# A change to a kernel

A Trainium2 kernel in Tile for eight cores. Each change is traced through the code before it is run; then its result is given, and at the end why.

## The inputs

From the reference program:

~~~python
kernel_name = 'mk_seq_postln_d1_jaxref_r4_d491ce'
~~~

The reference program's inputs, by name, type and shape, before any split over the cores:

~~~text
L0_attn_x: bfloat16 [2, 2048, 256]
L0_attn_Wq_w: bfloat16 [256, 256]
L0_attn_Wq_b: bfloat16 [256]
L0_attn_Wk_w: bfloat16 [256, 256]
L0_attn_Wk_b: bfloat16 [256]
L0_attn_Wv_w: bfloat16 [256, 256]
L0_attn_Wv_b: bfloat16 [256]
L0_attn_convq_w: bfloat16 [256, 256, 3]
L0_attn_convq_b: bfloat16 [256]
L0_attn_convk_w: bfloat16 [256, 256, 3]
L0_attn_convk_b: bfloat16 [256]
L0_attn_qproj_w: bfloat16 [256, 512]
L0_attn_qproj_b: bfloat16 [256]
L0_attn_kproj_w: bfloat16 [256, 512]
L0_attn_kproj_b: bfloat16 [256]
L0_attn_tau1_w: bfloat16 [512, 1, 3]
L0_attn_tau1_b: bfloat16 [512]
L0_attn_tau2_w: bfloat16 [16, 512, 1]
L0_attn_tau2_b: bfloat16 [16]
L0_attn_del1_w: bfloat16 [512, 1, 3]
L0_attn_del1_b: bfloat16 [512]
L0_attn_del2_w: bfloat16 [16, 512, 1]
L0_attn_del2_b: bfloat16 [16]
L0_attn_out_w: bfloat16 [256, 256]
L0_attn_out_b: bfloat16 [256]
L0_ffn_weight: bfloat16 [256, 256]
L0_ffn_bias: bfloat16 [256]
L0_ffn_delta_w: bfloat16 [256, 8]
L0_ffn_delta_act: bfloat16 [1]
~~~

## The kernel

This version passes the check below. Parts that the changes do not touch are left out, as marked.

~~~python
from concourse import mybir
import concourse.bass as bass
f32 = mybir.dt.float32
bf16 = mybir.dt.bfloat16
i32 = mybir.dt.int32
ACT = mybir.ActivationFunctionType
ALU = mybir.AluOpType
AX = mybir.AxisListType
L, D = 2048, 256
GROUPS = [list(range(8))]
UQ = 256
NU = 16
# ... lines 13 to 23 left out
def kernel(tc, ins, outs):
    nc = tc.nc
    I = {k.replace("L0_attn_", "").replace("L0_ffn_", "f_"): v for k, v in ins.items()}
# ... lines 27 to 29 left out
    a_ = nc.snap(pid // 4)
    g_ = nc.snap(pid % 4)
    dr = nc.dram_tensor("gates", [8, 32, 512], bf16)
    with tc.tile_pool(name="sb", bufs=1) as sb, tc.tile_pool(
        name="wk", bufs=2
    ) as wk, tc.tile_pool(name="ps", bufs=1, space=bass.MemoryType.PSUM) as ps:
        def psA(shape, dt=f32):
            return ps.tile(shape, dt, name="psA", tag="A", bufs=2)
        def psB(shape, dt=f32):
            return ps.tile(shape, dt, name="psB", tag="B", bufs=3)
        def psO(shape, dt=f32):
            return ps.tile(shape, dt, name="psO", tag="O", bufs=1)
        wd = sb.tile([128, 2, 2, 6], bf16, name="wd")
        for k, n in enumerate(("tau1_w", "del1_w")):
            (nc.sync, nc.scalar)[k].dma_start(
                out=wd[:, k], in_=I[n].rearrange("(cc p par) one j -> p cc (par one j)", cc=2, p=128)
            )
        x_sb = sb.tile([128, 16, 256], bf16, name="x_sb")
        for q, e in enumerate((nc.sync, nc.scalar, nc.sync, nc.scalar)):
            e.dma_start(
                out=x_sb[:, 4 * q : 4 * q + 4, :],
                in_=x[0, 512 * q : 512 * q + 512, :].rearrange("(n p) c -> p n c", p=128),
# ... lines 52 to 59 stand in the diff
                out=C_sb[n][:], in_=I["conv%s_w" % n].rearrange("(oc p) i j -> p oc (i j)", p=128)
            )
        for n in ("k", "q"):
            W_sb[n] = sb.tile([128, 2, 256], bf16, name="W_" + n)
            nc.sync.dma_start(
                out=W_sb[n][:], in_=I["W%s_w" % n].rearrange("(ic p) c -> p ic c", p=128)
# ... lines 66 to 77 stand in the diff
                out=b1[:, 4 * k : 4 * k + 4].rearrange("p (cc par) -> p cc par", cc=2),
                in_=I[n].rearrange("(cc p par) -> p cc par", cc=2, p=128),
            )
        Wt2 = sb.tile([32, 512], bf16, name="Wt2")
        nc.gpsimd.dma_start(out=Wt2[0:16, :], in_=I["tau2_w"].rearrange("h c one -> h (c one)"))
        nc.gpsimd.dma_start(out=Wt2[16:32, :], in_=I["del2_w"].rearrange("h c one -> h (c one)"))
        b2 = sb.tile([32, 1], bf16, name="b2")
        nc.gpsimd.dma_start(out=b2[0:16, :], in_=I["tau2_b"].rearrange("(h one) -> h one", one=1))
        nc.gpsimd.dma_start(out=b2[16:32, :], in_=I["del2_b"].rearrange("(h one) -> h one", one=1))
# ... lines 87 to 129 left out
        with tc.manual_schedule(engines={E.PE, E.Activation, E.DVE, E.Pool}):
            warm = psO([128, 512])
            def dummies(n, t, first=True):
                for _ in range(n):
                    nc.tensor.matmul(
                        t[:, 256:512], lhsT=zero[:, 0:128], rhs=zero[:, 0:256],
                        start=first, stop=True, skip_group_check=True,
                    )
            gdum = sb.tile([1, 1], bf16, name="gdum")
            nc.scalar.activation(gdum[:], zero[0:1, 0:1], ACT.Gelu)
            dummies(14, warm)
            xT = sb.tile([128, 2, 2052], bf16, name="xT")
            nc.vector.memset(xT[:, :, 0:2], 0.0)
            nc.vector.memset(xT[:, :, 2050:2052], 0.0)
            QX = sb.tile([128, 2, 2048], bf16, name="QX")
            KX = sb.tile([128, 2, 2048], bf16, name="KX")
# ... lines 146 to 152 stand in the diff
                nc.vector.memset(cb[n][:], 0.0)
            for b in (32, 96):
                nc.vector.memset(cb["q"][b : b + 16], 1.0)
                nc.vector.memset(cb["q"][b : b + 1], 0.0)
# ... lines 157 to 167 stand in the diff
                    for cc in range(2):
                        nc.tensor.transpose(
                            pt[:, cc, 128 * n : 128 * n + 128],
                            x_sb[:, 4 * g4 + n, 128 * cc : 128 * cc + 128],
                            ident[:],
# ... lines 173 to 182 stand in the diff
            nc.vector.tensor_copy(b1f[:], b1[:])
# ... lines 184 to 190 stand in the diff
                    nc.tensor.matmul(
                        pd[:], lhsT=dg[:, 3 * i + j, :], rhs=xo[:, (i // 2) % 2, j : j + 512],
                        start=(j == 0), stop=(j == 2),
                    )
                return pd
            def conv_ew(i, e):
                acc = sb.tile([128, 512], f32, name="acc%d" % i)
                cc = (i // 2) % 2
                e.tensor_scalar(acc[:], xo[:, cc, 0:512], wdf[:, 3 * i : 3 * i + 1], None, op0=ALU.mult)
                for j in (1, 2):
                    e.scalar_tensor_tensor(
                        acc[:], xo[:, cc, j : j + 512], wdf[:, 3 * i + j : 3 * i + j + 1], acc[:],
                        op0=ALU.mult, op1=ALU.add,
                    )
                return acc
            def gelu(i, t):
                nc.scalar.activation(gl[:, i, :], t[:], ACT.Gelu, bias=b1f[:, i : i + 1])
# ... lines 208 to 239 stand in the diff
                pb_ = psB([128, 2, 3, 64])
                for qk, n in enumerate(("q", "k")):
                    hs = slice(64 * qk, 64 * qk + 64)
                    for j in range(3):
                        for oc in range(2):
                            nc.tensor.matmul(
                                pb_[:, qk, j, :],
                                lhsT=C_sb[n][:, oc, ic * 384 + j : ic * 384 + 384 : 3],
                                rhs=PT[:, 2 + oc, hs],
# ... lines 249 to 258 left out
            def foldA(cc):
                pa_ = psB([128, 2, 192])
                for qk, n in enumerate(("q", "k")):
                    k = 0
                    for ic in range(2):
                        for bt in (Bh, Bl):
                            nc.tensor.matmul(
                                pa_[:, qk, :], lhsT=W_sb[n][:, ic, 128 * cc : 128 * cc + 128],
                                rhs=bt[:, ic, qk].rearrange("p j h -> p (j h)"),
                                start=(k == 0), stop=(k == 3),
                            )
                            k += 1
                nc.vector.tensor_copy(Ah[:, cc].rearrange("p a j h -> p a (j h)"), pa_[:])
                nc.vector.tensor_tensor(
# ... lines 273 to 305 stand in the diff
                bt_, pbias = bqk[n]
                pbz = psB([128, 4])
                for j in range(3):
                    k = 0
                    for ic in range(2):
                        for bt in (Bh, Bl):
                            for half in range(2):
                                nc.tensor.matmul(
                                    pbz[64 * half : 64 * half + 64, j : j + 1], lhsT=bt[:, ic, qk, j, :],
                                    rhs=bt_[:, 0, ic : ic + 1], start=(k == 0), stop=(k == 3),
                                )
                            k += 1
                for oc in range(2):
                    for half in range(2):
                        nc.tensor.matmul(
                            pbz[64 * half : 64 * half + 64, 3:4], lhsT=PT[:, 2 + oc, 64 * qk : 64 * qk + 64],
                            rhs=bt_[:, 1, oc : oc + 1], start=(oc == 0), stop=(oc == 1),
                        )
                bc = sb.tile([128, 5], f32, name="bc_" + n)
                nc.vector.tensor_copy(bc[:, 0:4], pbz[:])
                nc.vector.tensor_copy(bc[:, 4:5], pbias[:])
# ... lines 327 to 373 stand in the diff
                    src = pk[half][:] if pool == "B" else pk[:, half]
                    if half == half_ev:
# ... lines 376 to 432 stand in the diff
                    nc.tensor.transpose(pt[:, cc, :], Wv_sb[:, 128 * cc : 128 * cc + 128], ident[0:64, 0:64])
                nc.scalar.copy(WvT[:], pt[:])
            def vproj(hf):
                pv = psB([128, 8, 64])
                for n in range(8):
                    for cc in range(2):
                        t0 = 2 + 128 * (8 * hf + n)
                        nc.tensor.matmul(
                            pv[:, n, :], lhsT=xT[:, cc, t0 : t0 + 128], rhs=WvT[:, cc, :],
                            start=(cc == 0), stop=(cc == 1),
                        )
# ... lines 444 to 463 stand in the diff
                for oc in range(2):
                    nc.tensor.transpose(pt[:, oc, :], ow_sb[:, oc, 128 * ch : 128 * ch + 128], ident[:])
                nc.scalar.copy(owT[:, ch, :].rearrange("p (a b) -> p a b", a=2), pt[:])
            obf = sb.tile([128, 256], f32, name="obf")
            xres = sb.tile([128, 4, 256], f32, name="xres")
            def resid():
                pob = psB([128, 256])
                for r in range(2):
                    nc.tensor.matmul(
                        pob[:], lhsT=bv_sb[:, r : r + 1].to_broadcast([128, 128]), rhs=owT[:, r, :],
# ... lines 474 to 481 left out
            rscb = sb.tile([128, 17], f32, name="rscb")
            wmul = sb.tile([128, 16], f32, name="wmul")
            fwf = sb.tile([128, 512], f32, name="fwf")
            def scales():
                nc.scalar.activation(sca[:, 0:16].rearrange("p (a b) -> p a b", a=2), dw_sb[:], ACT.Tanh, scale=4.0)
                nc.scalar.activation(sca[:, 16:17], da_sb[:], ACT.Tanh, scale=4.0)
                nc.scalar.activation(scb[:], sca[:], ACT.Exp, scale=0.34657359027997264)
                nc.scalar.activation(rscb[:], sca[:], ACT.Exp, scale=-0.34657359027997264)
                nc.gpsimd.tensor_scalar(wmul[:], scb[:, 0:16], scb[:, 16:17], None, op0=ALU.mult)
                nc.gpsimd.tensor_copy(fwf[:], fw_sb[:].rearrange("p a b -> p (a b)"))
            def quantise(dst, src, nb, inv_extra, mul_extra, e, sfx):
                am = wk.tile([128, nb], f32, name="am" + sfx)
# ... lines 494 to 519 stand in the diff
                )
                e.tensor_scalar(mg[:], mg[:], 1.0, 6291456.0, op0=ALU.max, op1=ALU.mult)
                e.tensor_tensor(xs[:], xs[:], mg[:], op=ALU.add)
                e.tensor_tensor(xs[:], xs[:], mg[:], op=ALU.subtract)
                e.tensor_tensor(
                    dst.rearrange("p (b k) -> p b k", k=32), xs[:].rearrange("p (b k) -> p b k", k=32),
                    pw[:].unsqueeze(2).to_broadcast([128, nb, 32]), op=ALU.mult,
                )
            fwq = sb.tile([128, 2, 256], bf16, name="fwq")
            fwT = sb.tile([128, 2, 256], bf16, name="fwT")
            wq = quantise(
                fwq[:].rearrange("p a b -> p (a b)"), fwf[:], 16, rscb[:, 0:16], wmul[:], nc.gpsimd, "w"
            )
            def fwt(dc):
                pt = psB([128, 2, 128], bf16)
                for oc in range(2):
                    nc.tensor.transpose(pt[:, oc, :], fwq[:, oc, 128 * dc : 128 * dc + 128], ident[:])
# ... lines 537 to 546 stand in the diff
                b = 64 * hh
                tl = psA([128, 1024])
                for c in range(2):
                    k0 = 1024 * kh + 512 * c
                    nc.tensor.matmul(
# ... lines 552 to 560 stand in the diff
            def mpath(u):
                qs, p = divmod(u, 2)
                q0 = UQ * qs
                mn = mneg[u % 2]
                pm = psB([128, 256])
                for qt in range(2):
                    nc.tensor.matmul(
                        pm[:, 128 * qt : 128 * qt + 128], lhsT=mn[:, qt, :], rhs=ident[:], start=True, stop=True
                    )
                for hh in range(2):
# ... lines 571 to 599 stand in the diff
                if s == 0:
                    Osb["ps", u] = psO([128, UQ])
                po = Osb["ps", u][:]
                for c in range(2):
                    for kk in range(2):
                        for hh in range(2):
                            kt = 4 * s + 2 * c + kk
                            q4 = 2 * hh + kk
                            nc.tensor.matmul(
                                po[32 * q4 : 32 * q4 + 32, :], lhsT=VX[:, kt, 2 * p + hh, :],
                                rhs=Pt[j, c, hh][:, kk, :], start=(kt < 2), stop=(kt >= 14),
                                skip_group_check=True,
                            )
                if s == 3:
                    ob = wk.tile([128, UQ], bf16, name="Osb", bufs=3)
                    nc.scalar.copy(ob[:], po)
                    Osb["sb", u] = ob
            snd = {}
            def norm(u):
# ... lines 619 to 630 left out
                nc.vector.tensor_tensor(
                    snd[qb][:, 2 * h : 2 * h + 2, 32 * p : 32 * p + 32].rearrange("q t (h d) -> q t h d", h=2),
                    pn[:, :, 0:32].rearrange("q t (h d) -> q t h d", h=2),
                    rl[:].unsqueeze(3).to_broadcast([128, 2, 2, 16]), op=ALU.mult,
                )
                if p == 1:
                    (nc.vector if u == 15 else nc.gpsimd).tensor_copy(
                        snd[qb][:, 4 + 2 * h : 4 + 2 * h + 2, :], snd[qb][:, 2 * h : 2 * h + 2, :]
                    )
# ... lines 640 to 645 stand in the diff
                nc.gpsimd.tensor_scalar(rs[:], ag[:, 1:2], 1e-5, None, op0=ALU.add)
                nc.gpsimd.tensor_tensor(rs[:], rs[:], mhalf[:], op=ALU.pow)
                return ag, rs
            def post(qb):
                e = nc.vector if qb == 3 else nc.gpsimd
                rc = wk.tile([128, 8, 64], bf16, name="rc")
# ... lines 652 to 655 left out
                    )
                    c_.wait_inc(rv, inc, acquire=[rc[:]])
                own = wk.tile([128, 256], bf16, name="own")
# ... lines 659 to 698 stand in the diff
                with tc.collective(replica_groups=GROUPS, shared_outs=[ev[:]], sems=1) as c_:
                    (rv,) = c_.sems
# ... lines 701 to 707 left out
            todo = {}
            def at(step, f, *args):
                todo.setdefault(step, []).append((f, args))
            def chain(step, gen):
# ... lines 712 to 764 stand in the diff
~~~

## The check

Each version is built for the chip and then run in the instruction-level simulator with its race detector on. The run must end, and the outputs must be finite and agree with the reference within bounds. A version can fail by a data race, a semaphore race, a deadlock, NaN or inf, wrong values, a read of memory that it has not written, or a refusal by the build. The simulator fills memory that was never written with NaN and refuses most reads of bytes that still belong to an earlier tile. Tile gives a tile its slot at its first write; tiles of one tag take their slots in the order in which the code first writes them, while other ready work may be reordered; a deadlock over slots is found when the kernel is built.

## Change 1, to the kernel above

~~~diff
--- before.py
+++ after.py
@@ -52,8 +52,6 @@
             )
         C_sb, W_sb = {}, {}
         P_sb = sb.tile([128, 512], bf16, name="P_sb")
-        nc.scalar.dma_start(out=P_sb[64:128, :], in_=I["kproj_w"][:, :])
-        nc.scalar.dma_start(out=P_sb[0:64, :], in_=I["qproj_w"][:, :])
         for n, e in (("k", nc.sync), ("q", nc.scalar)):
             C_sb[n] = sb.tile([128, 2, 768], bf16, name="C_" + n)
             e.dma_start(
@@ -66,12 +64,14 @@
             )
         ident = sb.tile([128, 128], bf16, name="ident")
         zero = sb.tile([128, 512], bf16, name="zero")
+        nc.vector.memset(ident[:], 1.0)
         nc.vector.memset(zero[:], 0.0)
-        nc.vector.memset(ident[:], 1.0)
         nc.gpsimd.affine_select(
             out=ident[:], in_=ident[:], compare_op=ALU.is_equal, fill=0.0, base=0,
             pattern=[[-1, 128]], channel_multiplier=1,
         )
+        nc.gpsimd.dma_start(out=P_sb[64:128, :], in_=I["kproj_w"][:, :])
+        nc.gpsimd.dma_start(out=P_sb[0:64, :], in_=I["qproj_w"][:, :])
         b1 = sb.tile([128, 8], bf16, name="b1")
         for k, n in enumerate(("tau1_b", "del1_b")):
             nc.gpsimd.dma_start(
@@ -146,7 +146,7 @@
             scl = sb.tile([32, 1], f32, name="scl")
             nc.vector.memset(scl[:], 0.5)
             nc.vector.memset(scl[0:16, :], 0.125)
-            W2T = sb.tile([128, 8, 32], bf16, name="W2T")
+            W2T = sb.tile([128, 8, 128], bf16, name="W2T")
             nc.vector.memset(W2T[:], 0.0)
             cb = {n: sb.tile([128, 1], f32, name="cb_" + n) for n in "qk"}
             for n in "qk":
@@ -157,11 +157,35 @@
                 nc.vector.memset(cb["k"][b : b + 1], 1.0)
             sel = sb.tile([128, 4, 2, 2, 128], bf16, name="sel")
             nc.gpsimd.memset(sel[:], 0.0)
+            selD = sb.tile([128, 2, 128], bf16, name="selD")
+            nc.gpsimd.memset(selD[:], 0.0)
+            dl = sb.tile([128, 2, 512], bf16, name="dl")
+            nc.gpsimd.memset(dl[:], 0.0)
+            mneg = [sb.tile([128, 2, 128], bf16, name="mneg%d" % i) for i in range(2)]
+            for t in mneg:
+                nc.gpsimd.memset(t[:], 0.0)
+            mhalf = sb.tile([128, 1], f32, name="mhalf")
+            nc.gpsimd.memset(mhalf[:], -0.5)
+            selN = sb.tile([128, 34], bf16, name="selN")
+            nc.gpsimd.memset(selN[:], 0.0)
+            VX = sb.tile([128, 16, 4, 32], bf16, name="VX")
+            nc.gpsimd.memset(VX[:], 1.0)
+            for q4 in range(4):
+                hh = q4 // 2
+                rows = slice(32 * q4, 32 * q4 + 32)
+                for c0, w, off in ((16 * hh, 16, 0), (32 + hh, 1, 16)):
+                    nc.gpsimd.affine_select(
+                        out=selN[rows, c0 : c0 + w], in_=selN[rows, c0 : c0 + w],
+                        compare_op=ALU.not_equal, fill=1.0, base=-off,
+                        pattern=[[-1, w]], channel_multiplier=1,
+                    )
             dg = sb.tile([128, 18, 128], bf16, name="dg")
             wdf = sb.tile([128, 24], f32, name="wdf")
             nc.vector.tensor_copy(wdf[:], wd[:].rearrange("p a b c -> p (a b c)"))
-            for i in range(18):
-                nc.vector.tensor_scalar(dg[:, i, :], ident[:], wdf[:, i : i + 1], None, op0=ALU.mult)
+            def diag(i0, i1):
+                for i in range(i0, i1):
+                    nc.vector.tensor_scalar(dg[:, i, :], ident[:], wdf[:, i : i + 1], None, op0=ALU.mult)
+            diag(0, 9)
             for g4 in range(4):
                 pt = psB([128, 2, 512], bf16)
                 for n in range(4):
@@ -173,10 +197,11 @@
                         )
                 dst = xT[:, :, 2 + 512 * g4 : 2 + 512 * g4 + 512]
                 dummies(2, warm)
-                if g4 != 1:
+                if g4 % 2:
                     nc.scalar.copy(dst, pt[:])
                 else:
                     nc.vector.tensor_copy(dst, pt[:])
+                    diag(9 if g4 == 0 else 14, 14 if g4 == 0 else 18)
             xo = sb.tile([128, 2, 514], bf16, name="xo")
             nc.vector.tensor_copy(xo[:], xT[:, :, bass.ds(g_ * 512 + 1, 514)])
             b1f = sb.tile([128, 8], f32, name="b1f")
@@ -184,7 +209,7 @@
             b2h = sb.tile([32, 1], f32, name="b2h")
             nc.vector.tensor_scalar(b2h[:], b2[:], 0.5, None, op0=ALU.mult)
             gl = sb.tile([128, 8, 512], bf16, name="gl")
-            pg = psO([32, 512])
+            pg = psO([128, 512])
             def conv_pe(i):
                 pd = psA([128, 512])
                 for j in range(3):
@@ -208,32 +233,19 @@
             def w2(i, first, last):
                 nc.tensor.matmul(pg[:], lhsT=W2T[:, i, :], rhs=gl[:, i, :], start=first, stop=last)
             c6 = conv_ew(6, nc.vector)
-            pt = psB([128, 4, 32], bf16)
+            PT = sb.tile([128, 4, 128], bf16, name="PT")
+            ptP = psB([128, 4, 128], bf16)
+            for k in range(4):
+                nc.tensor.transpose(ptP[:, k, :], P_sb[:, 128 * k : 128 * k + 128], ident[:])
+            ptW = psB([128, 4, 32], bf16)
             for i in range(4):
                 cc, par = i // 2, i % 2
                 nc.tensor.transpose(
-                    pt[:, i, :], Wt2[:, cc * 256 + par : cc * 256 + 256 : 2], ident[0:32, 0:32]
-                )
-            nc.vector.tensor_copy(W2T[:, 0:4, 0:16], pt[:, :, 0:16])
-            nc.vector.tensor_copy(W2T[:, 4:8, 16:32], pt[:, :, 16:32])
-            PT = sb.tile([128, 4, 128], bf16, name="PT")
-            pt = psB([128, 4, 128], bf16)
-            for k in range(4):
-                nc.tensor.transpose(pt[:, k, :], P_sb[:, 128 * k : 128 * k + 128], ident[:])
-            c7 = conv_ew(7, nc.vector)
-            nc.vector.tensor_copy(PT[:], pt[:])
-            gelu(0, conv_pe(0))
-            gelu(1, conv_pe(1))
-            gelu(2, conv_pe(2))
-            w2(0, True, False)
-            gelu(3, conv_pe(3))
-            gelu(6, c6)
-            w2(1, False, False)
-            gelu(4, conv_pe(4))
-            w2(2, False, False)
-            gelu(5, conv_pe(5))
-            w2(3, False, False)
-            gelu(7, c7)
+                    ptW[:, i, :], Wt2[:, cc * 256 + par : cc * 256 + 256 : 2], ident[0:32, 0:32]
+                )
+            nc.scalar.copy(PT[:], ptP[:])
+            nc.scalar.copy(W2T[:, 0:4, 0:16], ptW[:, :, 0:16])
+            nc.scalar.copy(W2T[:, 4:8, 16:32], ptW[:, :, 16:32])
             Bh = sb.tile([128, 2, 2, 3, 64], bf16, name="Bh")
             Bl = sb.tile([128, 2, 2, 3, 64], bf16, name="Bl")
             def foldB(ic):
@@ -273,33 +285,56 @@
                     Al[:, cc].rearrange("p a j h -> p a (j h)"), pa_[:],
                     Ah[:, cc].rearrange("p a j h -> p a (j h)"), op=ALU.subtract,
                 )
+            gelu(0, conv_pe(0))
+            gelu(1, conv_pe(1))
             foldB(0)
-            for i in (6, 4, 5, 7):
-                w2(i, False, i == 7)
+            c7 = conv_ew(7, nc.vector)
+            gelu(2, conv_pe(2))
+            gelu(3, conv_pe(3))
             foldB(1)
-            foldA(0)
-            foldA(1)
+            gelu(6, c6)
+            gelu(4, conv_pe(4))
+            gelu(5, conv_pe(5))
+            gelu(7, c7)
+            for k, i in enumerate((0, 1, 2, 3, 6, 4, 5, 7)):
+                w2(i, k == 0, k == 7)
             tg = sb.tile([32, 512], f32, name="tg")
-            nc.scalar.activation(tg[:], pg[:], ACT.Tanh, bias=b2h[:], scale=0.5)
+            nc.scalar.activation(tg[:], pg[0:32, :], ACT.Tanh, bias=b2h[:], scale=0.5)
             td = sb.tile([32, 512], bf16, name="td")
             nc.vector.tensor_scalar(td[:], tg[:], scl[:], scl[:], op0=ALU.mult, op1=ALU.add)
             with tc.collective(replica_groups=GROUPS, shared_outs=[dr[:]], sems=1) as cc_:
                 (recv,) = cc_.sems
                 inc = cc_.remote_dma_broadcast_einops(dr[:], td[:], remote_sem=recv, repeat="R p f -> S R p f")
                 cc_.wait_inc(recv, inc, acquire=[dr[:]])
-            tb = sb.tile([128, 2, 512], bf16, name="tb")
-            for pair in range(2):
+            tb = sb.tile([128, 4, 256], bf16, name="tb")
+            def tbload(c, half, e):
+                src = dr[bass.ds(a_ * 4 + c, 1), bass.ds(g_ * 4, 4), 256 * half : 256 * half + 256]
+                e.dma_start(
+                    out=tb[64 * half : 64 * half + 64, c, :],
+                    in_=src.rearrange("one h t -> (one h) t").unsqueeze(1).to_broadcast([4, 16, 256]),
+                )
+            for half, e in ((0, nc.sync), (1, nc.gpsimd)):
+                tbload(0, half, e)
+                src = dr.rearrange("(a pr hf) h t -> a hf pr h t", a=2, hf=2)[
+                    bass.ds(a_, 1), half, :, bass.ds(g_ * 4 + 16, 4), :
+                ]
+                e.dma_start(
+                    out=dl[64 * half : 64 * half + 4], in_=src.rearrange("one pr h t -> (one h) pr t")
+                )
+            for c in range(1, 4):
                 for half in range(2):
-                    src = dr[bass.ds(a_ * 4 + (2 * pair + half), 1), bass.ds(g_ * 4, 4), :]
-                    (nc.sync, nc.gpsimd)[half].dma_start(
-                        out=tb[64 * half : 64 * half + 64, pair, :],
-                        in_=src.rearrange("one h t -> (one h) t").unsqueeze(1).to_broadcast([4, 16, 512]),
-                    )
+                    tbload(c, half, nc.sync)
+            foldA(0)
+            foldA(1)
             for s, r0 in ((2, 0), (2, 16), (3, 48), (0, 0), (0, 48), (1, 16)):
                 nc.vector.tensor_copy(
                     sel[:, s].rearrange("q a p (hh r) -> q (a p) hh r", hh=2)[:, :, :, r0 : r0 + 16],
                     ident[:].rearrange("q (ap hh d) -> q ap hh d", hh=2, d=16),
                 )
+            nc.vector.tensor_tensor(
+                selD[:].rearrange("q p (hh r) -> q (p hh) r", hh=2)[:, :, 33], ident[:, 0:4], ident[:, 64:68],
+                op=ALU.add,
+            )
             btot, bed = {}, {}
             def biases(n):
                 qk = "qk".index(n)
@@ -327,47 +362,48 @@
                 tot = sb.tile([128, 1], f32, name="btot_" + n)
                 nc.vector.tensor_reduce(tot[:], bc[:], axis=AX.X, op=ALU.add)
                 btot[n], bed[n] = tot, bc
-            hi = {n: sb.tile([128, 2, 512], bf16, name="hi_" + n) for n in "qk"}
-            lo = {n: sb.tile([128, 2, 512], bf16, name="lo_" + n) for n in "qk"}
-            qp = sb.tile([128, 2, 512], f32, name="qp")
-            def project(n, pair, ccs=(0, 1), pp=None):
+            hi = {"k": sb.tile([128, 2, 512], bf16, name="hi_k"), "q": sb.tile([128, 4, 256], bf16, name="hi_q")}
+            lo = {"k": sb.tile([128, 2, 512], bf16, name="lo_k"), "q": sb.tile([128, 4, 256], bf16, name="lo_q")}
+            qp = sb.tile([128, 4, 256], f32, name="qp")
+            qf = sb.tile([128, 4, 256], f32, name="qf")
+            def project(n, c):
                 qk = "qk".index(n)
-                if pp is None:
-                    pp = psB([128, 512])
-                k = 6 * ccs[0]
-                for cc in ccs:
+                w = 512 if n == "k" else 256
+                pp = psB([128, w])
+                k = 0
+                for cc in range(2):
                     for at in (Ah, Al):
                         for j in range(3):
                             for half in range(2):
-                                t0 = 512 * (2 * pair + half) + j + 1
+                                t0 = 2 * w * c + w * half + j + 1
                                 nc.tensor.matmul(
                                     pp[64 * half : 64 * half + 64, :], lhsT=at[:, cc, qk, j, :],
-                                    rhs=xT[:, cc, t0 : t0 + 512], start=(k == 0), stop=(k == 11),
+                                    rhs=xT[:, cc, t0 : t0 + w], start=(k == 0), stop=(k == 11),
                                 )
                             k += 1
-                return pp
-            def edge(n, pair, pp):
-                if pair == 0:
+                        yield pp
+                if c == 0:
                     nc.vector.tensor_tensor(pp[0:64, 0:1], pp[0:64, 0:1], bed[n][0:64, 0:1], op=ALU.subtract)
+                elif c == (1 if n == "k" else 3):
+                    nc.vector.tensor_tensor(
+                        pp[64:128, w - 1 : w], pp[64:128, w - 1 : w], bed[n][64:128, 2:3], op=ALU.subtract
+                    )
+                if n == "k":
+                    nc.scalar.activation(hi["k"][:, c], pp[:], ACT.Identity, bias=btot["k"][:])
+                    nc.vector.scalar_tensor_tensor(
+                        lo["k"][:, c], pp[:], btot["k"][:], hi["k"][:, c], op0=ALU.add, op1=ALU.subtract
+                    )
                 else:
-                    nc.vector.tensor_tensor(
-                        pp[64:128, 511:512], pp[64:128, 511:512], bed[n][64:128, 2:3], op=ALU.subtract
-                    )
-            def kpieces(pair, pp):
-                edge("k", pair, pp)
-                nc.scalar.activation(hi["k"][:, pair], pp[:], ACT.Identity, bias=btot["k"][:])
-                nc.vector.scalar_tensor_tensor(
-                    lo["k"][:, pair], pp[:], btot["k"][:], hi["k"][:, pair], op0=ALU.add, op1=ALU.subtract
-                )
+                    nc.scalar.activation(qp[:, c], pp[:], ACT.Identity, bias=btot["q"][:])
             def krep(pair, p, pool, half_ev):
                 pk = [psB([128, 512]) for _ in range(2)] if pool == "B" else psA([128, 2, 512])
-                for m, t in enumerate((hi, lo)):
+                for m, (w, t) in enumerate(((sel[:, 2, :, p, :], hi["k"]), (sel[:, 3, :, p, :], lo["k"]), (None, dl))):
                     for half in range(2):
                         hb = slice(64 * half, 64 * half + 64)
                         nc.tensor.matmul(
                             pk[half][:] if pool == "B" else pk[:, half],
-                            lhsT=sel[hb, 2 + m, half, p, :], rhs=t["k"][hb, pair],
-                            start=(m == 0), stop=(m == 1),
+                            lhsT=selD[hb, p, :] if w is None else w[hb, half, :], rhs=t[hb, pair],
+                            start=(m == 0), stop=(m == 2),
                         )
                 for half in range(2):
                     dst = KX[:, p, 1024 * pair + 512 * half : 1024 * pair + 512 * half + 512]
@@ -376,57 +412,36 @@
                         nc.vector.tensor_scalar(dst, src, cb["k"][:], None, op0=ALU.add)
                     else:
                         nc.scalar.activation(dst, src, ACT.Identity, bias=cb["k"][:])
-            def kdelta(pair):
-                for p in range(2):
-                    for hh in range(2):
-                        src = dr[bass.ds(a_ * 4 + 2 * pair, 2), bass.ds(g_ * 4 + (16 + 2 * p + hh), 1), :]
-                        (nc.sync, nc.gpsimd)[p if pair == 0 else 0].dma_start(
-                            out=KX[64 * hh + 33 : 64 * hh + 34, p, 1024 * pair : 1024 * pair + 1024],
-                            in_=src.rearrange("r one t -> one r t"),
-                        )
-            qf = sb.tile([128, 2, 512], f32, name="qf")
-            def qsplit(pair, ch, e):
-                cs = slice(256 * ch, 256 * ch + 256)
-                e.tensor_tensor(qf[:, pair, cs], qp[:, pair, cs], tb[:, pair, cs], op=ALU.mult)
-                nc.scalar.copy(hi["q"][:, pair, cs], qf[:, pair, cs])
-                e.tensor_tensor(lo["q"][:, pair, cs], qf[:, pair, cs], hi["q"][:, pair, cs], op=ALU.subtract)
-            def qrep(pair, ch):
-                cs = slice(256 * ch, 256 * ch + 256)
+            def qsplit(c, e):
+                e.tensor_tensor(qf[:, c], qp[:, c], tb[:, c], op=ALU.mult)
+                nc.scalar.copy(hi["q"][:, c], qf[:, c])
+                e.tensor_tensor(lo["q"][:, c], qf[:, c], hi["q"][:, c], op=ALU.subtract)
+            def qrep(c):
                 for p in range(2):
                     pq = psB([128, 2, 256])
                     for half in range(2):
                         for m, t in enumerate((hi, lo)):
                             nc.tensor.matmul(
-                                pq[:, half], lhsT=sel[:, m, half, p, :], rhs=t["q"][:, pair, cs],
+                                pq[:, half], lhsT=sel[:, m, half, p, :], rhs=t["q"][:, c],
                                 start=(m == 0), stop=(m == 1),
                             )
-                    dst = QX[:, p, 1024 * pair : 1024 * pair + 1024].rearrange("q (a b) -> q a b", a=2)[:, :, cs]
-                    nc.scalar.activation(dst, pq[:], ACT.Identity, bias=cb["q"][:])
-            pk0 = project("k", 0)
+                    nc.scalar.activation(
+                        QX[:, p, 512 * c : 512 * c + 512].rearrange("q (a b) -> q a b", a=2), pq[:],
+                        ACT.Identity, bias=cb["q"][:],
+                    )
+            def drain(g):
+                for _ in g:
+                    pass
             biases("k")
-            kpieces(0, pk0)
-            pq0 = project("q", 0)
+            biases("q")
+            drain(project("k", 0))
+            drain(project("q", 0))
             krep(0, 0, "A", 1)
             krep(0, 1, "A", 1)
-            kdelta(0)
-            biases("q")
-            edge("q", 0, pq0)
-            nc.scalar.activation(qp[:, 0], pq0[:], ACT.Identity, bias=btot["q"][:])
-            pk1 = project("k", 1, (0,))
-            qsplit(0, 0, nc.vector)
-            qrep(0, 0)
-            project("k", 1, (1,), pk1)
+            qsplit(0, nc.vector)
+            qrep(0)
             late_loads()
-            mneg = [sb.tile([128, 2, 128], bf16, name="mneg%d" % i) for i in range(2)]
-            for t in mneg:
-                nc.gpsimd.memset(t[:], 0.0)
-            VX = sb.tile([128, 16, 4, 32], bf16, name="VX")
-            nc.gpsimd.memset(VX[:], 1.0)
             WvT = sb.tile([128, 2, 64], bf16, name="WvT")
-            mhalf = sb.tile([128, 1], f32, name="mhalf")
-            nc.gpsimd.memset(mhalf[:], -0.5)
-            selN = sb.tile([128, 34], bf16, name="selN")
-            nc.gpsimd.memset(selN[:], 0.0)
             def wvt():
                 pt = psB([128, 2, 64], bf16)
                 for cc in range(2):
@@ -444,20 +459,6 @@
                 nc.scalar.copy(
                     VX[:, 8 * hf : 8 * hf + 8, :, 0:16], pv[:].rearrange("p n (h d) -> p n h d", h=4)
                 )
-            def q1():
-                pq1 = project("q", 1)
-                edge("q", 1, pq1)
-                nc.scalar.activation(qp[:, 1], pq1[:], ACT.Identity, bias=btot["q"][:])
-            def selectors():
-                for q4 in range(4):
-                    hh = q4 // 2
-                    rows = slice(32 * q4, 32 * q4 + 32)
-                    for c0, w, off in ((16 * hh, 16, 0), (32 + hh, 1, 16)):
-                        nc.gpsimd.affine_select(
-                            out=selN[rows, c0 : c0 + w], in_=selN[rows, c0 : c0 + w],
-                            compare_op=ALU.not_equal, fill=1.0, base=-off,
-                            pattern=[[-1, w]], channel_multiplier=1,
-                        )
             owT = sb.tile([128, 2, 256], bf16, name="owT")
             def owt(ch):
                 pt = psB([128, 2, 128], bf16)
@@ -494,26 +495,29 @@
                 s3 = src.rearrange("p (b k) -> p b k", k=32)
                 nc.vector.tensor_reduce(am[:], s3, axis=AX.X, op=ALU.max, apply_absolute_value=True)
                 e.tensor_scalar(am[:], am[:], 1e-30, None, op0=ALU.max)
+                yield 2
                 pw = wk.tile([128, nb], f32, name="pw" + sfx)
                 nc.vector.tensor_scalar(
                     pw[:].bitcast(i32), am[:].bitcast(i32), 0x7F800000, None, op0=ALU.bitwise_and
                 )
+                yield 1
                 iv = wk.tile([128, nb], f32, name="iv" + sfx)
                 nc.vector.reciprocal(iv[:], pw[:])
                 if len(inv_extra.shape) == 2 and inv_extra.shape[1] == 1:
                     e.tensor_scalar(iv[:], iv[:], inv_extra, 4.0, op0=ALU.mult, op1=ALU.mult)
                 else:
-                    nc.vector.scalar_tensor_tensor(iv[:], iv[:], 4.0, inv_extra, op0=ALU.mult, op1=ALU.mult)
-                if mul_extra is not None:
-                    e.tensor_tensor(pw[:], pw[:], mul_extra, op=ALU.mult)
-                e.tensor_scalar(pw[:], pw[:], 0.25, None, op0=ALU.mult)
+                    e.tensor_tensor(iv[:], iv[:], inv_extra, op=ALU.mult)
+                    e.tensor_scalar(iv[:], iv[:], 4.0, None, op0=ALU.mult)
                 xs = wk.tile([128, nb * 32], f32, name="xs" + sfx)
                 e.tensor_tensor(
                     xs[:].rearrange("p (b k) -> p b k", k=32), s3,
                     iv[:].unsqueeze(2).to_broadcast([128, nb, 32]), op=ALU.mult,
                 )
                 e.tensor_scalar(xs[:], xs[:], 6.0, -6.0, op0=ALU.min, op1=ALU.max)
-                yield
+                if mul_extra is not None:
+                    e.tensor_tensor(pw[:], pw[:], mul_extra, op=ALU.mult)
+                e.tensor_scalar(pw[:], pw[:], 0.25, None, op0=ALU.mult)
+                yield 4
                 mg = wk.tile([128, nb * 32], f32, name="mg" + sfx)
                 nc.vector.tensor_scalar(
                     mg[:].bitcast(i32), xs[:].bitcast(i32), 0x7F800000, None, op0=ALU.bitwise_and
@@ -537,10 +541,9 @@
                 nc.scalar.copy(fwT[:, dc, :].rearrange("p (a b) -> p a b", a=2), pt[:])
             Osb = {}
             def SA(i, hh):
-                u, s = divmod(i, 4)
+                u, qt, kh = order[i]
                 qs, p = divmod(u, 2)
-                qt, kh = divmod(s, 2) if u else (s % 2, s // 2)
-                if s == 0 and hh == 0:
+                if ("mx", u) not in Osb:
                     Osb["mx", u] = wk.tile([128, 2, 2, 2], f32, name="mx", bufs=3)
                 mx = Osb["mx", u]
                 q0 = UQ * qs + 128 * qt
@@ -552,9 +555,8 @@
                         tl[:, 512 * c : 512 * c + 512], lhsT=QX[b : b + 64, p, q0 : q0 + 128],
                         rhs=KX[b : b + 64, p, k0 : k0 + 512], start=True, stop=True,
                     )
-                    yield
                 nc.vector.tensor_reduce(mx[:, qt, hh, kh : kh + 1], tl[:], axis=AX.X, op=ALU.max)
-                if s == 3 and hh == 1:
+                if i == final[u] and hh == 1:
                     nc.vector.tensor_reduce(
                         mneg[u % 2][:, :, 32:128:64], mx[:], axis=AX.X, op=ALU.max, negate=True
                     )
@@ -571,29 +573,24 @@
                     r = 64 * hh + 32
                     nc.scalar.copy(QX[r : r + 1, p, q0 : q0 + UQ], pm[r : r + 1, :])
             Pt = {}
-            def SB(j, hh):
+            def SB(j, hhs):
                 u, s = divmod(j, 4)
                 qs, p = divmod(u, 2)
                 q0 = UQ * qs
-                b = 64 * hh
                 for c in range(2):
-                    tl = psB([128, 2, UQ])
+                    tl = {hh: psB([128, 2, UQ]) for hh in hhs}
                     for kk in range(2):
                         kt = 4 * s + 2 * c + kk
-                        nc.tensor.matmul(
-                            tl[:, kk, :], lhsT=KX[b : b + 64, p, 128 * kt : 128 * kt + 128],
-                            rhs=QX[b : b + 64, p, q0 : q0 + UQ], start=True, stop=True,
-                        )
-                    pt_ = wk.tile([128, 2, UQ], bf16, name="Pt", bufs=12)
-                    nc.scalar.activation(pt_[:], tl[:], ACT.Exp)
-                    Pt[j, c, hh] = pt_
-                    yield
-            def both(i, j, hh):
-                a = SA(i, hh) if i < 64 else iter(())
-                b = SB(j, 1 - hh) if 0 <= j < 64 else iter(())
-                for _ in range(3):
-                    next(a, None)
-                    next(b, None)
+                        for hh in hhs:
+                            b = 64 * hh
+                            nc.tensor.matmul(
+                                tl[hh][:, kk, :], lhsT=KX[b : b + 64, p, 128 * kt : 128 * kt + 128],
+                                rhs=QX[b : b + 64, p, q0 : q0 + UQ], start=True, stop=True,
+                            )
+                    for hh in hhs:
+                        pt_ = wk.tile([128, 2, UQ], bf16, name="Pt", bufs=16)
+                        nc.scalar.activation(pt_[:], tl[hh][:], ACT.Exp)
+                        Pt[j, c, hh] = pt_
             def PV(j):
                 u, s = divmod(j, 4)
                 qs, p = divmod(u, 2)
@@ -640,6 +637,7 @@
             def ln_stats(y, sfx):
                 st = wk.tile([128, 6], f32, name="st" + sfx)
                 nc.vector.bn_stats(st[:], y)
+                yield 1
                 ag = wk.tile([128, 2], f32, name="ag" + sfx)
                 nc.vector.bn_aggr(ag[:], st[:])
                 rs = wk.tile([128, 1], f32, name="rs" + sfx)
@@ -659,40 +657,41 @@
                 e.tensor_copy(
                     own[:].rearrange("p (r c) -> p r c", r=4), rc[:, bass.ds(a_ * 4, 4), :]
                 )
-                yield 3
+                yield 6
                 pt_ = psB([128, 2, 128], bf16)
                 for ch in range(2):
                     nc.tensor.transpose(pt_[:, ch, :], own[:, 128 * ch : 128 * ch + 128], ident[:])
                 oT = wk.tile([128, 2, 128], bf16, name="oT")
                 nc.scalar.copy(oT[:], pt_[:])
-                yield 1
+                yield 2
                 ph = psB([128, 256])
                 for ch in range(2):
                     nc.tensor.matmul(ph[:], lhsT=oT[:, ch, :], rhs=owT[:, ch, :], start=(ch == 0), stop=(ch == 1))
                 y = wk.tile([128, 256], f32, name="y")
                 nc.vector.tensor_tensor(y[:], ph[:], xres[:, qb], op=ALU.add)
-                ag, rs = ln_stats(y[:], "a")
+                yield 1
+                ag, rs = yield from ln_stats(y[:], "a")
                 y1 = wk.tile([128, 256], f32, name="y1")
                 e.tensor_scalar(y1[:], y[:], ag[:, 0:1], rs[:], op0=ALU.subtract, op1=ALU.mult)
-                yield 2
+                yield 4
                 xq = wk.tile([128, 256], bf16, name="xq")
-                for _ in quantise(xq[:], y1[:], 8, rscb[:, 16:17], None, e, "a"):
-                    yield 2
+                yield from quantise(xq[:], y1[:], 8, rscb[:, 16:17], None, e, "a")
                 yb = wk.tile([128, 256], f32, name="yb")
                 nc.gpsimd.tensor_tensor(yb[:], y1[:], fb_sb[:], op=ALU.add)
-                yield 3
+                yield 6
                 pt_ = psB([128, 2, 128], bf16)
                 for dc in range(2):
                     nc.tensor.transpose(pt_[:, dc, :], xq[:, 128 * dc : 128 * dc + 128], ident[:])
                 xqT = wk.tile([128, 2, 128], bf16, name="xqT")
                 nc.scalar.copy(xqT[:], pt_[:])
-                yield 1
+                yield 2
                 pz = psB([128, 256])
                 for dc in range(2):
                     nc.tensor.matmul(pz[:], lhsT=xqT[:, dc, :], rhs=fwT[:, dc, :], start=(dc == 0), stop=(dc == 1))
                 z = wk.tile([128, 256], f32, name="z")
                 nc.vector.tensor_tensor(z[:], pz[:], yb[:], op=ALU.add)
-                ag, rs = ln_stats(z[:], "b")
+                yield 1
+                ag, rs = yield from ln_stats(z[:], "b")
                 zo = wk.tile([128, 256], bf16, name="zo")
                 e.tensor_scalar(zo[:], z[:], ag[:, 0:1], rs[:], op0=ALU.subtract, op1=ALU.mult)
                 ev = wk.tile([128, 8, 256], bf16, name="ev")
@@ -712,53 +711,72 @@
                 n = next(gen, None)
                 if n is not None:
                     at(step + n, chain, step + n, gen)
-            def k1a():
-                kpieces(1, pk1)
-            def k1b(p):
-                krep(1, p, "B", -1)
-                if p == 1:
-                    kdelta(1)
-            at(0, k1a)
-            at(0, qsplit, 0, 1, nc.gpsimd)
-            at(1, k1b, 0)
-            at(1, k1b, 1)
-            at(2, wvt)
-            at(2, qrep, 0, 1)
-            at(3, vproj, 0)
-            at(3, vproj, 1)
-            at(4, selectors)
-            at(4, q1)
-            at(5, qsplit, 1, 0, nc.gpsimd)
-            at(7, qrep, 1, 0)
-            at(9, qsplit, 1, 1, nc.gpsimd)
-            at(11, qrep, 1, 1)
-            at(12, owt, 0)
-            at(13, owt, 1)
-            at(14, resid)
-            at(15, scales)
-            at(16, next, wq, None)
-            at(18, next, wq, None)
-            at(22, fwt, 0)
-            at(23, fwt, 1)
-            LAG = 5
-            last = 64 + LAG + 1
-            i = 0
-            while i <= last or any(k >= i for k in todo):
-                j = i - LAG
-                both(i, j, 0)
-                if i % 4 == 0 and 4 <= i <= 64:
-                    mpath(i // 4 - 1)
-                if 0 <= j - 1 < 64:
-                    PV(j - 1)
-                    if (j - 1) % 4 == 3:
-                        at(i, norm, (j - 1) // 4)
-                    if (j - 1) % 16 == 15:
-                        at(i, lambda s, q: chain(s, post(q)), i, (j - 1) // 16)
-                elif i < 64:
-                    if i == 0:
-                        warm = psO([128, 512])
-                    dummies(6, warm)
-                both(i, j, 1)
-                for f, args in todo.pop(i, []):
+            order = [(u, qt, kh) for kh in range(2) for u in range(2) for qt in range(2)]
+            order += [(u, qt, kh) for u in range(2, NU) for qt in range(2) for kh in range(2)]
+            final = {u: max(i for i, o in enumerate(order) if o[0] == u) for u in range(NU)}
+            k1 = project("k", 1)
+            q1 = project("q", 1)
+            q2 = project("q", 2)
+            q3 = project("q", 3)
+            for h in range(4):
+                at(h, next, k1, None)
+            at(4, next, k1, None)
+            at(4, krep, 1, 0, "B", -1)
+            at(5, krep, 1, 1, "B", -1)
+            at(8, wvt)
+            at(9, vproj, 0)
+            at(10, vproj, 1)
+            for n, (c, g) in enumerate(((1, q1), (2, q2), (3, q3))):
+                h0 = 14 + 14 * n
+                for k in range(5):
+                    at(h0 + k // 2, next, g, None)
+                at(h0 + 6, qsplit, c, nc.gpsimd)
+                at(h0 + 10, qrep, c)
+            at(31, owt, 0)
+            at(32, owt, 1)
+            at(34, resid)
+            at(35, scales)
+            at(37, chain, 37, wq)
+            at(53, fwt, 0)
+            at(54, fwt, 1)
+            nb = 0
+            pv = 0
+            h = 0
+            extra = {30, 44}
+            warm = psO([128, 512])
+            while pv < 64 or any(k >= h for k in todo):
+                i, hh = divmod(h, 2)
+                if i < 64:
+                    SA(i, hh)
+                if h >= 2 * 64 and nb < 128:
+                    if nb % 2:
+                        SB(nb // 2, (0,))
+                        nb += 1
+                    else:
+                        SB(nb // 2, (0, 1))
+                        nb += 2
+                else:
+                    for _ in range(3 if h in extra else 1):
+                        if nb < 128 and h >= 2 * final[nb // 8] + 4:
+                            SB(nb // 2, (1 - nb % 2,))
+                            nb += 1
+                if nb == 0 and i < 64:
+                    dummies(3, warm)
+                if hh == 0:
+                    for u in range(NU):
+                        if h == 2 * final[u] + 2:
+                            mpath(u)
+                    while pv < 64 and pv < nb // 2:
+                        if ("done", pv) not in Osb:
+                            break
+                        PV(pv)
+                        if pv % 4 == 3:
+                            at(h + 1, norm, pv // 4)
+                        if pv % 16 == 15:
+                            at(h + 1, lambda s, q: chain(s, post(q)), h + 1, pv // 16)
+                        pv += 1
+                    for j in range(nb // 2):
+                        Osb["done", j] = True
+                for f, args in todo.pop(h, []):
                     f(*args)
-                i += 1
+                h += 1
~~~

### Trace

1. Hunks in order.
 - P_sb loads move from the scalar queue to the gpsimd queue. The `ident` and `zero` memsets swap.
 - W2T becomes [128,8,128].
 - selD, dl, mneg, mhalf, selN and VX are set up early on Pool. `diag` is split in three.
 - xT copies are shared differently. pg becomes [128,512] (tag O).
 - ptP and ptW (tag B) are evacuated by ScalarE.
 - gelu, w2, foldB and foldA are reordered.
 - tb becomes [128,4,256] in eight loads, and dl gets two loads.
 - `project` becomes a generator holding one tag B tile. q chunks are 256 wide.
 - krep adds a third matmul in place of `kdelta`.
 - `quantise` and `ln_stats` yield numbers.
 - SA and SB become plain functions. Pt goes from 12 to 16 slots.
 - A new half-step loop uses `order`, `final`, `nb` and `pv`.

2. Setup. The first reader of P_sb is the `ptP` transpose, well after both loads. `affine_select` on ident follows its memset. dg 0–8 is written before the g4 loop, 9–13 at g4=0 and 14–17 at g4=2. All 18 are issued before `conv_pe(0)`, and `conv_pe(5)` needs up to index 17. ptP is 4·128·2 = 1024 bytes and ptW 256 bytes, each within a 2 KiB bank.

3. Gate matmul. `lhsT=W2T[:, i, :]` now has 128 columns, so pg needs 128 partitions, and it has them. Columns 32–127 stay zero from the memset. The tanh reads `pg[0:32, :]` with a 32-partition bias. One group runs in pg: the w2 loop starts at k=0 and stops at k=7. The old warm's last write is in the g4 loop, before pg's first write, so the single O slot passes on. The Trainium skill warns that a group's first matmul must clear the bits; `k == 0` does that.

4. Do the reordered convs stall? PE runs conv 0, 1, foldB(0), conv 2, 3, foldB(1), 4, 5, then w2. Tag A has two slots. gelu 0 and 1 free them before conv 2 and 3, and ScalarE meets gelus 0,1,2,3,6,4,5,7 in an order that never waits on a later PE item. c7 precedes gelu(7). No cycle.

5. dl load. `"(a pr hf) h t -> a hf pr h t"` gives rank 4a+2pr+half, which is time block 2·pair+half, the same as krep's `t[hb, pair]`. Is `(one h)` legal with pr between the two? `one` has size 1. tbload merges `one` (step 16384) with h (4 × 512 = 2048), which do not match in step either, and that form ran before the change, so a size-1 dim is not held to the step. The shapes [4,2,512] agree. The other rows of dl are zeroed on Pool.

6. selD. `[:, :, 33]` is [128,4], indexed by 2p+hh. The sum of `ident[:, 0:4]` and `ident[:, 64:68]` puts a 1 at q=2p+hh and q=64+2p+hh. Output row 64·hh+33 thus receives delta 2p+hh, the row `kdelta` wrote. Do other terms land on row 33? The sel slots for k use r0 0, 16 and 48, never 32–47. The printed cb["k"] setting of 1.0 is on `b : b + 1` only. So the row holds delta alone, from bf16 through an exact 1.0. The start and stop flags are m==0 and m==2.

7. q chunks. t0 = 512c+256·half+j+1, with maximum 1536+256+3 = 1795, ending at 2051 of 2052. tb takes rank c, columns 256·half, the same times. QX is written at 512c, split in two halves of 256. The edges fall at c=0 and at c=3 (q) or c=1 (k), column w−1. `biases` for both n run first, so bed and btot exist.

8. Generator trips. Four yields need a fifth `next` to evacuate. k1 runs at h=0,1,2,3 and 4, before `krep(1,0)` at 4. For q1, `h0 + k // 2` gives 14,14,15,15,16. qsplit is at 20 and qrep at 24.

9. `order`: i=0–3 use kh=0 for u=0,1, and i=4–7 use kh=1. final[0]=5, final[1]=7, final[u]=4u+3. The first kh=1 read is at h=8, after krep at 4–5. u=4 reads QX 512.. at h=32 (qrep(1) at 24). u=8 reads at 64 (qrep(2) at 38). u=12 reads at 96 (qrep(3) at 52). Every read is later in code than its writer.

10. mpath runs at 2·final+2: h=12, 16, 24 and so on. mneg[0] is written at h=11 and next at 23, so it is not overwritten early. SB for u needs h ≥ 2·final+4, after mpath. For the last unit mpath(15) is at h=128 and SB(60) at 129. mx needs two live tiles of three.

11. Does tag B starve? pp is held from h=14 to 16 (likewise 28–30 and 42–44), while SB at 15 and 16 takes two tiles per call, freed by Exp on ScalarE. Under strict rotation the fourth tile would want pp's slot and PE would stop. But a tile takes a free slot at its first write, so two slots remain to circulate. pm is freed too, by the ScalarE copies of row r. The double form SB(j,(0,1)) starts at h=128, with no pp alive. Closed by first-write allocation from the free slots.

12. Does Pt starve at 16? Each nb step writes two tiles and each PV frees four.
 - h=18: nb=5, 10 tiles live, then PV(0).
 - h=30: three calls, nb=19, pv=6: 38−24 = 14.
 - h=32: nb=21, pv=7: 14, then PV(7) and PV(8).
 - h=44: nb=35, pv=14: 70−56 = 14.
 - h=127: nb=118. h=128: nb=120, pv=57: 12.
 - h=130: nb=124, pv=58: 248−232 = 16, exactly full.
 - h=132: nb=128, pv=60: 16 again. h=134: PV(62), PV(63).
 The count never reaches 17.

13. O slot. New warm is written only while nb==0, that is h<14; PV(0) is at h=18. At s==3 `nc.scalar.copy(ob[:], po)` precedes the next u's first write in code, so two PVs in one step still pass. VX is filled at h=9–10.

14. Chains. wq at 37, 39, 40, 44; scales at 35; fwt at 53. `ln_stats` returns through `yield from`, and both callers use it. quantise multiplies iv by inv_extra and then by 4.0, the same power of two. A post chain spans about 36 half steps against 32 between posts, so two overlap on two-slot tags. The collective lines inside post are partly left out and unchanged.

15. Space. W2T adds 1536 bytes, selD 512, dl 2048, Pt 4096: about 8 KiB per partition. The total cannot be formed from the printed lines. The large printed tiles are a few KiB each.

16. Weighing. No fault was found. The riskiest points are Pt at exactly 16 live tiles, closed by the count at h=130 and 132, and pp held while SB circulates, closed by slots being taken at first write. The forecast is a pass; what doubt remains is in tag B and in the unseen collective lines.

Verdict before the run: it passes the check (chance of passing: 80 in 100).

### Result

The version passed the check.

## Why change 1 passed

A near version read memory that it had not written, or went out of bounds:

~~~text
concourse.bass_interp.WorkerFailure: Worker process crashed during simulation: 1 (exit code 1), 2 (exit code 1), 3 (exit code 1), 4 (exit code 1), 5 (exit code 1), 6 (exit code 1), 7 (exit code 1), 8 (exit code 1)
Worker 1 raised RuntimeError: Attempt to read data for sbuf tensor owT_673 (id: 74) accessed memory that's uninitialized
(The other workers' errors are in this exception's `raised`, and on stderr.)
~~~

From that version to this one:

~~~diff
--- before.py
+++ after.py
@@ -733,11 +733,11 @@
                 at(h0 + 6, qsplit, c, nc.gpsimd)
                 at(h0 + 10, qrep, c)
-            at(60, owt, 0)
-            at(61, owt, 1)
-            at(63, resid)
-            at(65, scales)
-            at(67, chain, 67, wq)
-            at(82, fwt, 0)
-            at(83, fwt, 1)
+            at(31, owt, 0)
+            at(32, owt, 1)
+            at(34, resid)
+            at(35, scales)
+            at(37, chain, 37, wq)
+            at(53, fwt, 0)
+            at(54, fwt, 1)
             nb = 0
             pv = 0
~~~

The easiest place to break was the timetable: first reads of `owT`, `xres`, `rscb` and `fwT` in `post` must come after their writers in code order, because Tile orders a read only behind writes already traced.

By the printed lines, nb reaches 35 at h=44, so `PV(15)` runs at h=46 and `post(0)` starts at 47. `yield 6` and `yield 2` put the matmul with `rhs=owT[:, ch, :]` and the `xres` add at 55, `rscb` at 64 and `fwT` at 76. Left-out lines in `post` could only shift these if they hold a yield.

`at(31, owt, 0)` and `at(32, owt, 1)` write `owT` before 55; `at(34, resid)` and `at(35, scales)` precede 55 and 64. `wq`, from `at(37, chain, 37, wq)`, ends at 44, before `at(53, fwt, 0)`, and both fwt calls precede 76.

The near version had `at(60, owt, 0)`: the matmul at 55 was traced before any write, and the message names `owT_673` as uninitialized. By the same count its `resid` at 63, `scales` at 65 and `fwt` at 82 and 83 were also late (not run; the crash came first). The rule comes from the code's order and the message.

On a chip. No chip run of this version is shown, and a pass in the simulator leaves that open.

The trace in hindsight. The forecast was right, but no step counted the decisive reads. Step 14 listed "scales at 35" and "fwt at 53" without timing their readers in `post`, and never treated `owt` or `resid`; step 16 ranked other risks.

Step 14 is false in "A post chain spans about 36 half steps against 32 between posts": the printed yields sum to 31 (47 to 78), and posts start at 47, 77, 109 and 135 (`PV(63)` runs at h=134), so the gaps are 30, 32 and 26.

Steps 9, 10 and 12 recount correctly, 16 live Pt tiles at h=130 and 132 included. The pass settles the doubts over tag B in step 11, the space total left open in step 15 and the collective lines left out in step 14.

To carry over. When a software timetable is rewritten in new step units, compute the step of each consumer's first read from its own yields and compare it with the step at which each producer is scheduled, for every buffer the consumer reads.
